# A change to a kernel

A Trainium2 kernel in raw Bass. Each change is traced through the code before it is run; then its result is given, and at the end why.

## The inputs

From the reference program:

~~~python
kernel_name = 'mk_flamingo_gated_d2_seqx_r4_8895c2'
~~~

The reference program's inputs, by name, type and shape:

~~~text
x: float32 [16, 128, 512]
ctx_2048: float32 [16, 128, 512]
g_xattn: float32 [2]
g_ffn: float32 [2]
L0_xattn_Wh: float32 [4, 128, 128]
L0_xattn_wg_w: float32 [512, 512]
L0_xattn_wo_w: float32 [512, 512]
L0_xattn_gn_gamma: float32 [512]
L0_xattn_gn_beta: float32 [512]
L0_ffn_gate_w: float32 [512, 8]
L0_ffn_w1: float32 [8, 512, 256]
L0_ffn_b1: float32 [8, 256]
L0_ffn_w2: float32 [8, 256, 512]
L0_ffn_b2: float32 [8, 512]
L0_ffn_shared_w1: float32 [512, 512]
L0_ffn_shared_b1: float32 [512]
L0_ffn_shared_w2: float32 [512, 512]
L0_ffn_shared_b2: float32 [512]
L1_xattn_ln_w: float32 [512]
L1_xattn_ln_b: float32 [512]
L1_xattn_wq: float32 [2048, 512]
L1_xattn_wq_scale: float32 []
L1_xattn_q_in_scale: float32 [512]
L1_xattn_wqx: float32 [2048, 512]
L1_xattn_wqx_scale: float32 []
L1_xattn_qx_in_scale: float32 [512]
L1_xattn_wk: float32 [1024, 512]
L1_xattn_wk_scale: float32 []
L1_xattn_k_in_scale: float32 [512]
L1_xattn_wv: float32 [1024, 512]
L1_xattn_wv_scale: float32 []
L1_xattn_v_in_scale: float32 [512]
L1_xattn_w_kv_x: float32 [2048, 512]
L1_xattn_qln_w: float32 [128]
L1_xattn_qln_b: float32 [128]
L1_xattn_kln_w: float32 [128]
L1_xattn_kln_b: float32 [128]
L1_xattn_qxln_w: float32 [128]
L1_xattn_qxln_b: float32 [128]
L1_xattn_kxln_w: float32 [128]
L1_xattn_kxln_b: float32 [128]
L1_xattn_wproj: float32 [512, 4096]
L1_xattn_proj_w_scale: float32 []
L1_xattn_proj_in_scale: float32 []
L1_xattn_proj_smooth: float32 [4096]
L1_ffn_W_up: float32 [512, 512]
L1_ffn_W_down: float32 [512, 512]
L1_ffn_W_gate: float32 [8, 512]
L1_ffn_W_expert: float32 [512, 512]
~~~

## The kernel

This version passes the check below. Parts that the changes do not touch are left out, as marked.

~~~python
import numpy as np
import concourse.bass as bass
from concourse import mybir
from contextlib import ExitStack, contextmanager
FP32 = mybir.dt.float32
F32R = mybir.dt.float32r
BF16 = mybir.dt.bfloat16
F16 = mybir.dt.float16
I16 = mybir.dt.int16
U32 = mybir.dt.uint32
ALU = mybir.AluOpType
ACT = mybir.ActivationFunctionType
AX = mybir.AxisListType
P = 128
B = 16
D = 512
KT = D // P
C = 4
J = B // C
# ... lines 20 to 26 left out
QH = 4
QG = 2
# ... lines 29 to 45 left out
def ramp(b):
    return bass.ds(b * P, P)
# ... lines 48 to 57 left out
def tile_statistics(nc, env, dve, stats, count, tiles, done=0):
# ... lines 59 to 63 left out
def three_products(nc, out, a_hi, a_lo, b_hi, b_lo, first, last):
    nc.tensor.matmul(out, a_hi, b_hi, start=first, stop=False)
    nc.tensor.matmul(out, a_hi, b_lo, start=False, stop=False)
    return nc.tensor.matmul(out, a_lo, b_hi, start=False, stop=last)
# ... lines 68 to 77 left out
        self.nc, self.env, self.rows, self.lo, self.hi, self.hs = nc, env, rows, lo, hi, hs
# ... lines 79 to 150 left out
    def at(self, i, delay):
        if not isinstance(i, int):
            return None
        n, rest = divmod(i - LATE_FIRST - delay, LATE_EVERY)
        return n if rest == 0 and 0 <= n < self.count else None
# ... lines 156 to 200 left out
class Retention:
# ... lines 202 to 205 left out
        self.nc, self.env = nc, env
        def at(name, kb, shape, dt=FP32):
            return mem.at("a_" + name, kb, shape, dt)
# ... lines 209 to 224 left out
        self.xn = [at(f"xn{i}", 112 + 8 * i, [P, J, D]) for i in range(2)]
        self.cT = [at(f"cT{i}", 128 + 8 * i, [P, J, KT, P]) for i in range(2)]
        self.pT = at("pT", 144, [P, KT, CW])
# ... lines 228 to 233 left out
    def sync(self, sp):
        env, dram = self.env, self.env.dram
# ... lines 236 to 249 left out
        for c in range(C):
            if c >= 2:
                sp.wait_ge(self.s_ps, c - 1)
# ... lines 253 to 258 left out
        nc, env = self.nc, self.env
# ... lines 260 to 266 left out
    def tensor(self, pe):
        nc, env = self.nc, self.env
        bank = env.bank
# ... lines 270 to 299 left out
        def scored(c):
# ... lines 301 to 308 left out
            last.then_inc(self.s_ps, 1)
# ... lines 310 to 325 left out
    def scalar(self, act):
        nc, env = self.nc, self.env
        bank = env.bank
# ... lines 329 to 337 left out
        nc.scalar.activation(env.gate_tanh[:], env.par[:, 0:4], ACT.Tanh).then_inc(self.tanh, 1)
# ... lines 339 to 346 left out
        for c in range(C):
            for h in range(KT):
                act.wait_ge(self.p_ps, c * KT + h + 1)
                if c:
                    act.wait_ge(self.s_ps, c)
                nc.scalar.activation(self.pT[:, h, :], bank[h][:], ACT.Copy).then_inc(self.p_sb, 1)
# ... lines 353 to 363 left out
    def vector(self, dve):
        nc, env = self.nc, self.env
        bank, v = env.bank, nc.vector
        def statistics(c):
            if c:
                dve.wait_ge(self.x_in[c], 16)
            else:
                for j in range(J):
                    dve.wait_ge(self.tile_in[j], 16)
                    v.bn_stats(env.st[:, j, :], env.x_res[:, j, :]).then_inc(self.stats, 1)
# ... lines 374 to 377 left out
        def normalise(c):
# ... lines 379 to 383 left out
            for j in range(J):
                t = c * J + j
                v.tensor_scalar(self.xn[c % 2][:, j, :], env.x_res[:, t, :], env.mv[:, t, 0:1], env.rstd[:, t:t + 1],
                                ALU.subtract, ALU.mult).then_inc(self.normed, 1)
# ... lines 388 to 394 left out
        def added(c):
            dve.wait_ge(self.s_ps, c + 1)
# ... lines 397 to 420 left out
        def half_constants():
# ... lines 422 to 438 left out
            v.tensor_tensor(env.k_w[:], env.col("head_wb", 2), env.sigma[:, 2:3], ALU.mult).then_inc(steps, 1)
# ... lines 440 to 446 left out
        v.tensor_tensor(self.m[1][:], bank[7][:].rearrange("p (h n) -> p h n", h=KT), self.m[0][:].bitcast(FP32),
                        ALU.subtract).then_inc(self.m_split, 1)
# ... lines 449 to 462 left out
        v.tensor_tensor(self.wo[1][:], self.wo_raw[:], self.wo[0][:].bitcast(FP32), ALU.subtract).then_inc(self.wo_lo, 1)
# ... lines 464 to 474 left out
class Values:
    A = ("u_ps", "u_sb", "o_ps", "o_in", "stat", "aggr", "eps_in", "root", "recip", "y_n", "t_ps", "y_T", "z_in", "hi_in",
         "lo_in", "out_ps", "x_in", "final")
    def __init__(self, nc, env, mem, sems, re, so):
        self.nc, self.env, self.re, self.so = nc, env, re, so
        def at(name, kb, shape, dt=FP32):
            return mem.at("v_" + name, kb, shape, dt)
        (self.u_ps, self.u_sb, self.o_ps, self.o_in, self.stat, self.aggr, self.eps_in, self.root, self.recip, self.y_n,
         self.t_ps, self.y_T, self.z_in, self.hi_in, self.lo_in, self.out_ps, self.x_in, self.final) = sems
# ... lines 484 to 488 left out
        self.st, self.mv = at("st", 157.25, [P, J, 6]), at("mv", 157.375, [P, J, 2])
# ... lines 490 to 514 left out
    def gpsimd(self, pool):
        so = self.so
        self.nc.gpsimd.memset(so.mhalf[:], -0.5).then_inc(so.ve_in, 1)
        pool.wait_ge(so.ve_in, 1)
# ... lines 519 to 525 left out
    def tensor(self, pe):
        nc, env, re, so = self.nc, self.env, self.re, self.so
        bank = env.bank
# ... lines 529 to 554 left out
        def turned(c):
            pe.wait_ge(self.y_n, c * J + J)
            for f in range(KT):
# ... lines 558 to 560 left out
                last.then_inc(self.t_ps, 1)
# ... lines 562 to 584 left out
    def scalar(self, act):
        nc, env = self.nc, self.env
        bank = env.bank
# ... lines 588 to 601 left out
        def turned(c):
            for f in range(KT):
                act.wait_ge(self.t_ps, c * KT + f + 1)
# ... lines 605 to 623 left out
    def vector(self, dve):
        nc, env, re, so = self.nc, self.env, self.re, self.so
        bank, v, st, mv = env.bank, nc.vector, self.st, self.mv
        def headed(c):
# ... lines 628 to 631 left out
            for j in range(J):
                v.bn_aggr(mv[:, j, :], st[:, j, :]).then_inc(self.aggr, 1)
            dve.wait_ge(self.aggr, c * J + J)
            v.tensor_scalar(self.va[:], mv[:, :, 1], GN_EPS, None, ALU.add).then_inc(self.eps_in, 1)
# ... lines 636 to 638 left out
            for j in range(J):
                if c:
                    dve.wait_ge(self.t_ps, c * KT)
                v.tensor_scalar(self.yn[:, j, :], self.o_sb[:, j, :], mv[:, j, 0:1], self.rs[:, j:j + 1],
                                ALU.subtract, ALU.mult).then_inc(self.y_n, 1)
        def turned(c):
# ... lines 645 to 651 left out
            for f in range(KT):
                dve.wait_ge(self.hi_in, c * KT + f + 1)
                v.tensor_tensor(self.z_lo[c % 2][:, f, :], self.z[:, f, :], self.z_hi[c % 2][:, f, :].bitcast(FP32),
                                ALU.subtract).then_inc(self.lo_in, 1)
        def projected(c):
            if c == 1:
                dve.wait_ge(self.y_n, C * J)
            if c == 2:
                dve.wait_ge(self.t_ps, C * KT)
                so.normalise(dve, 1, range(J))
            for j in range(J):
# ... lines 663 to 677 left out
                if c == 3 and j == 2:
                    dve.wait_ge(self.x_in, c * J + j + 1)
                    for t in range(c * J, c * J + J - 1):
                        v.bn_stats(env.st[:, t, :], env.x_res[:, t, :]).then_inc(self.final, 1)
# ... lines 682 to 712 left out
class Route:
# ... lines 714 to 719 left out
    def place(self, nc, ctx, mem):
        self.gT = mem.at("r_gT", 164, [P, CW], F32R)
        self.b2 = mem.at("r_b2", 166, [P, D], F32R)
        self.tok_in, self.word_in, self.b1_in, self.b2_in, self.gT_in = (
            ctx.enter_context(nc.semaphore("r_" + n)) for n in ("tok_in", "word_in", "b1_in", "b2_in", "gT_in"))
# ... lines 725 to 730 left out
class Sorting:
    N = SLOTS_N
    def __init__(self, nc, env, ctx, mem, xT, route, units):
        self.nc, self.env, self.xT, self.route, self.units = nc, env, xT, route, units
        at = [78.0]
        def sb(name, shape, dt=FP32):
            kb = at[0]
            at[0] += -(-int(np.prod(shape[1:])) // 8) * 32 / KB
            return mem.at("r_" + name, kb, shape, dt)
        self.xn = [mem.at(f"r_xn{c}", 88 + 8 * c, [P, J, D]) for c in range(C)]
# ... lines 741 to 767 left out
        (self.wg_in, self.wg_hi, self.wg_lo, self.normed, self.turned, self.hi_in, self.lo_in,
         self.lps, self.lsb, self.tps, self.lg_in, self.dif_in, self.e1_in, self.made, self.pad_in, self.scan_in, self.sort_ps,
         self.at_in, self.b2_raw_in, self.b2_hi_in, self.g_in, self.gtp, self.steps, self.gate_steps,
         self.ve_in, self.rs_in) = (
             ctx.enter_context(nc.semaphore("r_" + n)) for n in (
# ... lines 773 to 799 left out
    def row_factors(self, pool, c):
        nc, s = self.nc, slice(c * J, c * J + J)
        nc.gpsimd.tensor_scalar(self.ve[:], self.env.mv[:, s, 1], 1.0, LN_EPS, ALU.mult, ALU.add).then_inc(self.ve_in, 1)
        pool.wait_ge(self.ve_in, c + 2)
        nc.gpsimd.tensor_tensor(self.env.rstd[:, s], self.ve[:], self.mhalf[:], ALU.pow).then_inc(self.rs_in, 1)
# ... lines 805 to 816 left out
    def gate_low(self, pool):
        pool.wait_ge(self.wg_hi, 1)
        self.nc.gpsimd.tensor_tensor(self.wg[:, :, LOW:LOW + E], self.wg_raw[:, :, 0:E], self.wg[:, :, 0:E].bitcast(FP32),
                                     ALU.subtract).then_inc(self.wg_lo, 1)
    def normalise(self, dve, c, js):
        env = self.env
        dve.wait_ge(self.rs_in, c + 1)
        for j in js:
            t = c * J + j
            self.nc.vector.tensor_scalar(self.xn[c][:, j, :], env.x_res[:, t, :], env.mv[:, t, 0:1], env.rstd[:, t:t + 1],
                                         ALU.subtract, ALU.mult).then_inc(self.normed, 1)
# ... lines 828 to 839 left out
    def low(self, dve, c):
        for k in range(KT):
            dve.wait_ge(self.hi_in, c * KT + k + 1)
            self.nc.vector.tensor_tensor(self.xT[1][:, ck_lo(c, k)], self.env.bank[k][:],
                                         self.xT[0][:, ck(c, k)].bitcast(FP32), ALU.subtract).then_inc(self.lo_in, 1)
# ... lines 845 to 878 left out
        nc, env = self.nc, self.env
        bank, ident = env.bank, env.ident
# ... lines 881 to 915 left out
        nc, env = self.nc, self.env
# ... lines 917 to 921 left out
        nc, env = self.nc, self.env
# ... lines 923 to 937 left out
        nc, env = self.nc, self.env
        act.wait_ge(self.gtp, 1)
        nc.scalar.activation(self.route.gT[:], env.bank[7][:], ACT.Copy).then_inc(self.route.gT_in, 1)
    def vector(self, dve, sh):
        nc, env, route, N = self.nc, self.env, self.route, self.N
        v = nc.vector
        bank, cols, oh, eos = env.bank, self.cols, self.oh, self.eos
# ... lines 945 to 965 left out
        v.tensor_tensor(self.dif[:], self.top[:, :, 1], self.top[:, :, 0], ALU.subtract).then_inc(self.dif_in, 1)
# ... lines 967 to 996 left out
        v.tensor_tensor(self.begin[:], end, self.tiles[0][:, 4:], ALU.subtract).then_inc(steps, n_.one())
# ... lines 998 to 1048 left out
    def gates(self, dve):
        nc, env, route = self.nc, self.env, self.route
# ... lines 1051 to 1070 left out
        v.tensor_tensor(gpad[:, :, :, 2 * (E + 1):2 * (E + 1) + E], self.gsum[:].rearrange(spread, c=C), g_hi,
                        ALU.subtract).then_inc(self.g_in, 1)
        dve.wait_ge(self.b2_hi_in, 1)
        v.tensor_tensor(self.b2_lo[:], self.b2_raw[:], self.b2_hi[:].bitcast(FP32), ALU.subtract).then_inc(steps, n_.one())
# ... lines 1075 to 1090 left out
SLOTS = (80, 0, 16, 32, 48)
# ... lines 1092 to 1094 left out
    def at(self, name, kb, shape, dt=FP32):
        return self.nc.alloc_sbuf_tensor_at(name, shape, dt, offset=self.base + int(kb * KB))
class UnitWeights:
    def __init__(self, nc, env, ctx, mem):
        self.nc, self.env = nc, env
# ... lines 1100 to 1106 left out
        self.experts_in, self.raw_in0, self.raw_in1, self.hi_in, self.lo_in = (
            ctx.enter_context(nc.semaphore("u_" + n)) for n in ("experts_in", "raw_in0", "raw_in1", "hi_in", "lo_in"))
# ... lines 1109 to 1125 left out
class Routed:
# ... lines 1127 to 1129 left out
        self.nc, self.env, self.units, self.ready, self.route, self.so = nc, env, units, ready, route, sorting
# ... lines 1131 to 1184 left out
    def down(self, pe, s):
# ... lines 1186 to 1188 left out
        if s >= 2:
            pe.wait_ge(self.y_in, s - 1)
# ... lines 1191 to 1210 left out
    def scalar(self, act):
        nc, env = self.nc, self.env
# ... lines 1213 to 1228 left out
        def y_out(s):
# ... lines 1230 to 1232 left out
            nc.scalar.activation(self.y[s % 2][:], env.bank[6 + s % 2][:], ACT.Copy).then_inc(self.y_in, 1)
# ... lines 1234 to 1250 left out
        nc, env = self.nc, self.env
# ... lines 1252 to 1268 left out
    def sync(self, sp):
# ... lines 1270 to 1273 left out
        for s in range(SLOTS_N):
            sp.wait_ge(self.y_in, s + 1)
# ... lines 1276 to 1286 left out
class SharedAndQuantised:
    FS = 2 * HT
    def __init__(self, nc, env, ctx, mem, xT, units, hidden, ready, routed, n2, route, so):
        self.nc, self.env, self.xT, self.units, self.hid, self.ready, self.ro, self.route = (
            nc, env, xT, units, hidden, ready, routed, route)
# ... lines 1292 to 1294 left out
        self.xn = mem.at("z_xn", 136, [P, J, D])
# ... lines 1296 to 1301 left out
        (self.h_ps, self.h_in, self.lo_in, self.y_ps, self.x_in, self.stats, self.chain, self.n2_in, self.normed,
         self.turned, self.copied, self.y_in, self.clamped, self.whole, self.q_in, stored0, stored1) = (
             ctx.enter_context(nc.semaphore("z_" + n)) for n in (
# ... lines 1305 to 1325 left out
        nc, env = self.nc, self.env
        act.wait_ge(self.h_ps, self.FS)
        bank, bias = env.bank[self.FIRST_BANKS[f]], env.col("b1", 2 * E + f)
        nc.scalar.activation(self.h0[:, f, :], bank[:], ACT.Gelu, bias=bias)
        nc.scalar.activation(self.h0_hi[:, f, :], bank[:], ACT.Gelu, bias=bias).then_inc(self.h_in, 1)
    def first_low(self, dve, f):
        dve.wait_ge(self.h_in, f + 1)
        self.nc.vector.tensor_tensor(self.h0_lo[:, f, :], self.h0[:, f, :], self.h0_hi[:, f, :].bitcast(FP32),
                                     ALU.subtract).then_inc(self.lo_in, 1)
    def hidden(self, pe, c, fs):
        nc, env = self.nc, self.env
# ... lines 1337 to 1349 left out
        nc, env = self.nc, self.env
# ... lines 1351 to 1369 left out
    def turn(self, pe, c):
        nc, env = self.nc, self.env
        pe.wait_ge(self.normed, c * J + J)
        for k in range(KT):
            if c:
                pe.wait_ge(self.y_in, (c * KT - KT + k + 1) * 4)
            else:
                pe.wait_ge(self.ro.y_in, SLOTS_N)
# ... lines 1378 to 1393 left out
        nc, env = self.nc, self.env
# ... lines 1395 to 1401 left out
    def scaled(self, act, c, k, vs=range(4)):
        nc, env = self.nc, self.env
# ... lines 1404 to 1412 left out
        for v in vs:
            nc.scalar.activation(self.y[n % 2][:, v * CW:(v + 1) * CW], source, ACT.Identity,
                                 scale=env.qa[:, v * KT + k:v * KT + k + 1],
                                 bias=env.qb[:, v * KT + k:v * KT + k + 1]).then_inc(self.y_in, 1)
# ... lines 1417 to 1452 left out
        nc, env = self.nc, self.env
# ... lines 1454 to 1466 left out
    def low(self, dve, c, f):
# ... lines 1468 to 1470 left out
        nc.vector.tensor_tensor(self.hid.h_lo[u][:, i, :], self.hid.h[u][:, i, :],
                                self.hid.h_hi[u][:, i, :].bitcast(FP32), ALU.subtract).then_inc(self.lo_in, 1)
    def added(self, dve, c, j):
        nc, env = self.nc, self.env
# ... lines 1475 to 1477 left out
        nc.vector.scalar_tensor_tensor(env.x_res[:, t, :], env.bank[2 + j % 2][:], env.gate_tanh[:, 2:3],
                                       env.x_res[:, t, :], ALU.mult, ALU.add).then_inc(self.x_in, 1)
    def combine(self, dve, c, j):
        nc, env = self.nc, self.env
# ... lines 1482 to 1489 left out
    def statistics(self, dve, c, j):
        nc, env = self.nc, self.env
        t = c * J + j
        dve.wait_ge(self.x_in, t + 1)
        nc.vector.bn_stats(env.st[:, t, :], env.x_res[:, t, :]).then_inc(self.stats, 1)
        dve.wait_ge(self.stats, 2 * t + 1)
        nc.vector.bn_aggr(env.mv[:, t, :], env.st[:, t, :]).then_inc(self.stats, 1)
    def normalise(self, dve, c):
        nc, env = self.nc, self.env
# ... lines 1499 to 1501 left out
        for j in range(J):
            t = c * J + j
            nc.vector.tensor_scalar(self.xn[:, j, :], env.x_res[:, t, :], env.mv[:, t, 0:1], env.rstd[:, t:t + 1],
                                    ALU.subtract, ALU.mult).then_inc(self.normed, 1)
    def rounded(self, dve, c, k):
# ... lines 1507 to 1510 left out
        dve.wait_ge(self.y_in, n * 4 + 4)
# ... lines 1512 to 1571 left out
        nc, env = self.nc, self.env
# ... lines 1573 to 1580 left out
class Dense:
    STEPS = 7 + J
    def __init__(self, nc, env, ctx, mem, home, late, wp_in, a_ps, e_in, x_in, mhalf):
        self.nc, self.env, self.late = nc, env, late
        self.wp_in, self.a_ps, self.e_in, self.rows_in, self.mhalf = wp_in, a_ps, e_in, x_in, mhalf
        def at(name, kb, shape, dt=FP32):
            return mem.at("d_" + name, kb, shape, dt)
        kv, kvx, wq, wqx, spare = (SLOTS[h] for h in home)
        self.raw, self.w = {}, {}
        for name, hi, lo, n in (("gate1", 149, 147, P), ("up", spare, spare + 8, D), ("down", 139, 131, D),
                                ("expert", kv, kv + 8, D)):
            self.raw[name] = at("raw_" + name, lo, [P, KT, n])
# ... lines 1593 to 1599 stand in the diff
        self.dif, self.e1, self.s1, self.g0, self.g1, self.ve = (at(n, 159 + i / 16, [P, B]) for i, n in enumerate(
            ("dif", "e1", "s1", "g0", "g1", "ve")))
        (self.w_in, self.whi, self.wlo, self.stats, self.rstd_in, self.normed, self.turned, self.hi_in, self.lo_in,
         self.gate_ps, self.gate_out, self.gates, self.h_ps, self.hhi, self.hlo, self.rows_ps, self.added,
         self.out_in) = ctx.enter_context(cleared_semaphores(nc, ["d_" + n for n in (
             "w_in", "whi", "wlo", "stats", "rstd_in", "normed", "turned", "hi_in", "lo_in", "gate_ps", "gate_out", "gates",
             "h_ps", "hhi", "hlo", "rows_ps", "added", "out_in")]))
        self.n = {"up": 1, "down": 2, "gate1": 3, "expert": 4}
        self.bank = env.bank
# ... lines 1609 to 1620 left out
    def sync(self, sp):
# ... lines 1622 to 1624 left out
        for t in range(B):
            sp.wait_ge(self.added, self.shared_row(t))
            sp.dma_start(self.env.dram["out"][t], self.env.x_res[:, t, :]).then_inc(self.out_in, 16)
# ... lines 1628 to 1630 left out
        last = self.nc.scalar.activation(self.w[name][0][:, a:b, :], self.raw[name][:, a:b, :], ACT.Copy)
        if b == KT:
            last.then_inc(self.whi, 1)
    def low(self, dve, name, a, b):
# ... lines 1635 to 1637 left out
        if name == "gate1":
            self.nc.vector.tensor_tensor(hi[:, :, LOW:LOW + E], self.raw[name][:, :, 0:E], hi[:, :, 0:E].bitcast(FP32),
                                         ALU.subtract).then_inc(self.wlo, 1)
            return
        last = self.nc.vector.tensor_tensor(lo[:, a:b, :], self.raw[name][:, a:b, :], hi[:, a:b, :].bitcast(FP32),
                                            ALU.subtract)
        if b == KT:
            last.then_inc(self.wlo, 1)
    def statistics(self, dve, tiles):
        for t in tiles:
            dve.wait_ge(self.rows_in, 3 * B + t + 1)
            self.nc.vector.bn_stats(self.env.st[:, t, :], self.env.x_res[:, t, :]).then_inc(self.stats, 1)
    def aggregate(self, dve, c):
        dve.wait_ge(self.stats, c * 2 * J + J)
        for t in range(c * J, c * J + J):
            self.nc.vector.bn_aggr(self.env.mv[:, t, :], self.env.st[:, t, :]).then_inc(self.stats, 1)
    def rstd(self, pool, c):
        nc, env, s = self.nc, self.env, slice(c * J, c * J + J)
        pool.wait_ge(self.stats, c * 2 * J + 2 * J)
        nc.gpsimd.tensor_scalar(self.ve[:, s], env.mv[:, s, 1], 1.0, LN_EPS, ALU.mult, ALU.add).then_inc(self.rstd_in, 1)
        pool.wait_ge(self.rstd_in, 2 * c + 1)
        nc.gpsimd.tensor_tensor(env.rstd[:, s], self.ve[:, s], self.mhalf[:, 0:J], ALU.pow).then_inc(self.rstd_in, 1)
    def normalise(self, dve, c, js):
        env = self.env
        dve.wait_ge(self.rstd_in, 2 * c + 2)
        if c == 1:
            dve.wait_ge(self.a_ps, 2 * Q * B)
        if c >= 2:
# ... lines 1666 to 1672 stand in the diff
        for k in ks:
            if c * KT + k >= 2:
                pe.wait_ge(self.lo_in, c * KT + k - 1)
# ... lines 1676 to 1682 stand in the diff
        for k in ks:
            act.wait_ge(self.turned, c * KT + k + 1)
            self.nc.scalar.activation(self.hi[c][:, k, :], self.bank[2 + k % 2][:], ACT.Copy).then_inc(self.hi_in, 1)
    def x_lo(self, dve, c, ks):
        for k in ks:
            dve.wait_ge(self.hi_in, c * KT + k + 1)
            self.nc.vector.tensor_tensor(self.lo[c][:, k, :], self.bank[2 + k % 2][:], self.hi[c][:, k, :].bitcast(FP32),
                                         ALU.subtract).then_inc(self.lo_in, 1)
# ... lines 1691 to 1729 left out
    def turn_logits(self, pe, c):
# ... lines 1731 to 1733 left out
        for j in range(J):
            last = self.nc.tensor.matmul(self.bank[3][:, E * j:E * j + E], self.lgT[c % 2][:, ramp(j)], self.env.fold[:],
                                         start=True, stop=True)
        last.then_inc(self.gate_ps, 1)
    def best(self, dve, c):
# ... lines 1739 to 1746 left out
        v.tensor_tensor(self.dif[:, s], self.top[:, s, 1], self.top[:, s, 0], ALU.subtract).then_inc(self.gates, 1)
# ... lines 1748 to 1764 left out
    def up(self, pe, c, f):
        if c == 0 and f == 0:
            pe.wait_ge(self.wlo, self.n["up"])
            pe.wait_ge(self.lo_in, KT)
            pe.wait_ge(self.e_in, 3 * Q * B)
# ... lines 1770 to 1772 left out
        for k in range(KT):
            last = three_products(self.nc, self.bank[f % 2][:], w[0][:, k, ramp(f)], w[1][:, k, ramp(f)],
# ... lines 1775 to 1781 left out
    def h_low(self, dve, c, f):
        dve.wait_ge(self.hhi, c * KT + f + 1)
        self.nc.vector.scalar_tensor_tensor(self.h_lo[:, f, :], self.bank[f % 2][:], 0.0, self.h_hi[:, f, :].bitcast(FP32),
                                            ALU.max, ALU.subtract).then_inc(self.hlo, 1)
# ... lines 1786 to 1904 left out
def attention(nc, env, ctx, mem, ready, late, sh):
    n_ = "t_"
    def sb(name, kb, shape, dt=FP32):
        return mem.at(n_ + name, kb, shape, dt)
    NH = 2 * QH + 2 * QG
    KH = 2 * QH
    slots = [sb(f"slot{i}", kb, [P, 2, KT, D], F32R) for i, kb in enumerate(SLOTS)]
    halves16 = [sb(f"half{i}", kb, [P, 2, KT, D], F16) for i, kb in enumerate(SLOTS)]
    slots32 = [sb(f"raw{i}", kb, [P, 2, 4, D]) for i, kb in enumerate(SLOTS)]
    hn = sb("hn", 64, [P, NH, P])
    hT = sb("hT", 70, [P, NH, P])
    sc = sb("sc", 76, [P, KH, P])
# ... lines 1917 to 1924 stand in the diff
    c_hi = sb("c_hi", 164, [P, KT, P], F32R)
    c_lo = sb("c_lo", 166, [P, KT, P], F32R)
    cr0 = sb("cr0", 112, [P, KT, P])
    c0_hi = sb("c0_hi", 114, [P, KT, P], F32R)
    c0_lo = sb("c0_lo", 116, [P, KT, P], F32R)
# ... lines 1930 to 1941 stand in the diff
    b3 = [bank[i][:].rearrange("p (h n) -> p h n", n=P) for i in range(8)]
    M = Q * B
    FIRST, LOOPS = 3, 4
    KV, KVX, WQ_, WQX, SPARE = range(5)
    homes = [[1, 2, 4, 0, 3]]
    for _ in range(Q):
        kv, kvx, wq, wqx, spare = homes[-1]
        homes.append([spare, kv, kvx, wq, wqx])
    LAST_ROWS = (1, 3, 4, 5)
    ROW_PIECES = {1: range(0, 3), 2: range(3, 4), 3: range(4, 6), 4: range(6, 9), 5: range(9, 12), 6: range(12, 16)}
    de = Dense(nc, env, ctx, mem, homes[Q - 1], late, wp_in, a_ps, e_in, x_in, mhalf)
    def side(part):
        return slice((1 - part) * QH, (1 - part) * QH + QH)
# ... lines 1955 to 1968 left out
    def has(m):
        return not isinstance(m, int) or 0 <= m < M
    def later(m, first):
        return not isinstance(m, int) or m >= first
# ... lines 1973 to 2061 left out
    def gpsimd(pool):
        def context(m):
# ... lines 2064 to 2069 left out
            nc.gpsimd.tensor_tensor(c_lo[:], cr[:], c_hi[:].bitcast(FP32), ALU.subtract).then_inc(clo_in, 1)
        def rstd(m, part):
            lo, hi = ((KH, NH), (0, KH))[part]
            pool.wait_ge(red, m * 2 + part + 1)
            env.carry(pool)
            nc.gpsimd.tensor_scalar(ve[:, lo:hi], ss[:, lo:hi], 1.0 / P, LN_EPS, ALU.mult, ALU.add
                                    ).then_inc(ve_in, 1)
            pool.wait_ge(ve_in, m * 2 + part + 1)
            nc.gpsimd.tensor_tensor(rs[:, lo:hi], ve[:, lo:hi], mhalf[:, lo:hi], ALU.pow).then_inc(rs_in, 1)
        def step(i, par, quarter):
# ... lines 2080 to 2085 left out
            if has(i + 2):
                context(i + 2)
            if has(i + 1):
# ... lines 2089 to 2092 left out
        nc.gpsimd.tensor_tensor(c0_lo[:], cr0[:], c0_hi[:].bitcast(FP32), ALU.subtract).then_inc(clo_in, 1)
# ... lines 2094 to 2102 left out
    def tensor(pe):
# ... lines 2104 to 2111 left out
        def keys_values(m, par, quarter):
# ... lines 2113 to 2115 left out
            pe.wait_ge(xh_in[par], (m - par) * 8 + 16)
            if later(m, 1):
                pe.wait_ge(n_in, m * 4 - 3)
            else:
                pe.wait_ge(sh.x_in, C * J - 1)
            project(bank[2][:, 0:256], w, 256, 512, xh[par], 2)
            project(bank[2][:, 256:512], w, 0, 256, xh[par], 3).then_inc(a_ps, 1)
        def context_keys_values(m, quarter):
# ... lines 2124 to 2127 left out
            if later(m, 1):
                pe.wait_ge(n_in, m * 4 - 2)
            else:
                pe.wait_ge(sh.x_in, C * J)
            hi, lo = (c_hi, c_lo) if later(m, 1) else (c0_hi, c0_lo)
            for k in range(KT):
                last = three_products(nc, bank[3][:], hi[:, k, :], lo[:, k, :], w[0][:, k, :], w[1][:, k, :], k == 0,
                                      k == KT - 1)
            last.then_inc(a_ps, 1)
        def queries(m, par, quarter):
            if opens(m):
                pe.wait_ge(q_w, 16 * (m // B + 1))
            if later(m, 1):
                pe.wait_ge(e_in, m * 3 - 1)
            project(bank[0][:], halves(m, quarter, WQ_), 0, D, xh[par], 0).then_inc(b_ps, 1)
            if opens(m):
                pe.wait_ge(qx_w, 16 * (m // B + 1))
            if later(m, 1):
                pe.wait_ge(e_in, m * 3)
            project(bank[1][:], halves(m, quarter, WQX), 0, D, xh[par], 1).then_inc(b_ps, 1)
        def turn(m):
            if later(m, 1):
                pe.wait_ge(ex_in, m * 2 - 1)
            else:
                pe.wait_ge(sh.copied, KT)
            for part, (out, heads) in enumerate(((4, range(KH, NH)), (0, range(0, QH)), (1, range(QH, KH)))):
                pe.wait_ge(n_in, m * 4 + part + 2)
                for n, h in enumerate(heads):
                    last = nc.tensor.transpose(b3[out][:, n, :], hn[:, h, :], env.ident[:])
                last.then_inc(t_ps, 1)
        def scores(m):
            pe.wait_ge(e_in, m * 3 + 3)
            for part in range(2):
                if part and later(m, 1):
                    pe.wait_ge(ex_in, m * 2)
                if part and later(m, 3):
                    pe.wait_ge(x_in, m - 2)
                for h in range(QH):
                    last = nc.tensor.matmul(b3[4 + part][:, h, :], hT[:, (1 - part) * QH + h, :],
                                            hT[:, KH + (1 - part) * QG + h // 2, :], start=True, stop=True)
                last.then_inc(s_ps, 1)
        def turn_probs(m):
            for part in range(2):
                pe.wait_ge(pn_in, m * 2 + part + 1)
                if later(m, 1):
                    pe.wait_ge(y_in, m * 8 - 4 + 4 * part)
                for h in range(QH):
                    last = nc.tensor.transpose(b3[6 + part][:, h, :], sc[:, (1 - part) * QH + h, :], env.ident[:])
# ... lines 2176 to 2187 stand in the diff
                pe.wait_ge(wp_in, m // B * 2 + 2)
            pe.wait_ge(cq_in, m * 2 + 2)
            pe.wait_ge(ex_in, read)
            if later(m, 1):
                pe.wait_ge(x_in, m)
            for h in range(KH):
                last = nc.tensor.matmul(bank[5][:], cq[par][:, h, :], wp[:, h, :], start=h == 0, stop=h == KH - 1)
            last.then_inc(pj_ps, 1)
        def step(i, par, quarter):
            if has(i + 1):
                keys_values(i + 1, 1 - par, quarter)
                context_keys_values(i + 1, quarter)
            if has(i - 1):
                turn_probs(i - 1)
            if has(i - 3):
                output(i - 3, 1 - par, min(i, M) * 2 if isinstance(i, int) else i * 2, quarter)
            if has(i):
                turn(i)
            if has(i - 1):
                attend(i - 1, 1 - par)
            if has(i):
                scores(i)
            if has(i + 1):
                queries(i + 1, 1 - par, quarter)
        def last_steps():
            pe.wait_ge(n_in, M * 4 - 2)
# ... lines 2214 to 2240 left out
    def scalar(act):
# ... lines 2242 to 2259 left out
        def squares_a(m):
            if later(m, 1):
                act.wait_ge(red, m * 2 - 1)
            for part in range(2):
# ... lines 2264 to 2275 left out
                nc.scalar.activation(sqk[:, part * QG:part * QG + QG, :], b3[2 + part][:, 0:2, :], ACT.Square,
                                     scale=1.0 if part else env.sigma[:, 2:3]).then_inc(sqa_in, 1)
        def values(m, par):
            if later(m, 2):
                act.wait_ge(pv_ps, m * 2 - 2)
            for part in range(2):
                nc.scalar.activation(vv[par][:, part * QG:part * QG + QG, :], b3[2 + part][:, 2:4, :], ACT.Copy,
                                     scale=1.0 if part else env.sigma[:, 3:4]).then_inc(vcp_in, 1)
        def squares_b(m):
            for part in range(2):
                act.wait_ge(b_ps, m * 2 + part + 1)
                nc.scalar.activation(hn[:, part * QH:part * QH + QH, :], b3[part][:], ACT.Square,
                                     scale=env.sigma[:, part:part + 1]).then_inc(sqb_in, 1)
        def exps(m):
            if later(m, 1):
                act.wait_ge(pt_ps, m * 2)
            for part in range(2):
                act.wait_ge(mx_in, m * 2 + part + 1)
                for n in range(QH):
                    h = (1 - part) * QH + n
                    last = nc.scalar.activation(sc[:, h, :], b3[4 + part][:, n, :], ACT.Exp, bias=mx[:, h:h + 1],
                                                accum_out=sm[:, h:h + 1])
                last.then_inc(ex_in, 1)
        def probs_out(m):
            for part in range(2):
                act.wait_ge(pt_ps, m * 2 + part + 1)
                nc.scalar.activation(pT[:, side(part), :], b3[6 + part][:], ACT.Copy).then_inc(pt_in, 1)
        def heads_out(m):
# ... lines 2304 to 2312 left out
            act.wait_ge(t_ps, m * 3 + 1)
            nc.scalar.activation(hT[:, KH:KH + QG, :], b3[4][:, 0:2, :], ACT.Identity, scale=env.k_w[:],
                                 bias=env.col("head_wb", 3))
            nc.scalar.activation(hT[:, KH + QG:NH, :], b3[4][:, 2:4, :], ACT.Identity, scale=env.col("head_wb", 6),
                                 bias=env.col("head_wb", 7)).then_inc(e_in, 1)
            for part in range(2):
                act.wait_ge(t_ps, m * 3 + 2 + part)
                nc.scalar.activation(hT[:, part * QH:part * QH + QH, :], b3[part][:], ACT.Identity,
                                     scale=env.q_wb[:, 2 * part:2 * part + 1],
                                     bias=env.q_wb[:, 2 * part + 1:2 * part + 2]).then_inc(e_in, 1)
        def scaled_out(m, quarter):
            if later(m, 1):
                act.wait_ge(cq_in, m * 2)
            for part in range(2):
                act.wait_ge(pv_ps, m * 2 + part + 1)
                for h in range(QH):
                    n = quarter_of(m, quarter) * 8 + (1 - part) * QH + h
                    nc.scalar.activation(y[:, part, ramp(h)], b3[6 + part][:, h, :], ACT.Copy,
                                         scale=env.smooth8[:, n:n + 1]).then_inc(y_in, 1)
        def step(i, par, quarter):
            if has(i - 1):
                exps(i - 1)
            if has(i):
                squares_b(i)
            if has(i + 1):
                squares_a(i + 1)
            if has(i - 1):
                probs_out(i - 1)
            if has(i):
# ... lines 2342 to 2344 left out
            if has(i + 1):
                values(i + 1, 1 - par)
# ... lines 2347 to 2350 left out
            if has(i - 1):
# ... lines 2352 to 2381 left out
    def vector(dve):
        def sums_a(m):
            dve.wait_ge(sqa_in, m * 2 + 2)
            nc.vector.tensor_reduce(ss[:, KH:NH], sqk[:], op=ALU.add, axis=AX.X).then_inc(red, 1)
        def sums_b(m):
            dve.wait_ge(sqb_in, m * 2 + 2)
            nc.vector.tensor_reduce(ss[:, 0:KH], hn[:, 0:KH, :], op=ALU.add, axis=AX.X).then_inc(red, 1)
        def normalise(bk, lo, hi):
# ... lines 2390 to 2398 stand in the diff
            normalise(3, KH + QG, NH)
        def normalise_b(m):
            dve.wait_ge(rs_in, m * 2 + 2)
            normalise(0, 0, QH)
            normalise(1, QH, KH)
        def maxima(m):
            for part in range(2):
                dve.wait_ge(s_ps, m * 2 + part + 1)
                nc.vector.tensor_reduce(mx[:, side(part)], b3[4 + part][:], op=ALU.max, axis=AX.X, negate=True
                                        ).then_inc(mx_in, 1)
        def probabilities(m):
            for part in range(2):
                s = side(part)
                dve.wait_ge(ex_in, m * 2 + part + 1)
                nc.vector.reciprocal(ri[:, s], sm[:, s]).then_inc(sum_in, 1)
                dve.wait_ge(sum_in, m * 2 + part + 1)
                nc.vector.tensor_tensor(sc[:, s, :], sc[:, s, :], ri[:, s].unsqueeze(2).broadcast_to([P, QH, P]),
                                        ALU.mult).then_inc(pn_in, 1)
        def rounded(m, par, part):
            dve.wait_ge(y_in, m * 8 + 4 * part + 4)
            if later(m, 2):
                dve.wait_ge(pj_ps, m - 1)
            round_fp8(nc, dve, rnd, m * 4 + 2 * part, y[:, part, :],
                      cq[par][:, side(part), :].rearrange("p h n -> p (h n)")).then_inc(cq_in, 1)
        def residual(m, quarter):
            dve.wait_ge(pj_ps, m + 1)
            row = env.x_res[:, m % B if quarter is None else bass.ds(m - quarter * B, 1), :]
            product = bank[5][:] if quarter is None else bank[5][:].unsqueeze(1)
            nc.vector.scalar_tensor_tensor(row, product, env.coef[:, 1:2], row, ALU.mult, ALU.add).then_inc(x_in, 1)
        def step(i, par, quarter):
            opened, split = late.at(i, 0), late.at(i, 2)
            if has(i - 1):
# ... lines 2431 to 2437 left out
            if has(i) and later(i, 1):
                sums_b(i)
            if has(i - 2):
                rounded(i - 2, par, 0)
            if number(i) == M - 3:
                de.normalise(dve, 0, range(2))
            if number(i) == M - 2:
                de.normalise(dve, 0, range(2, J))
            if opened is not None:
                late.means(dve, opened)
                late.centre_heads(dve, opened, 0)
            if split is not None:
# ... lines 2450 to 2455 stand in the diff
                sh.rounded(dve, C - 2, KT - 1)
            if has(i - 2):
                rounded(i - 2, par, 1)
            if has(i - 3):
                residual(i - 3, quarter)
            if opened is not None:
                late.centre_heads(dve, opened, 1)
            if split is not None:
# ... lines 2464 to 2469 stand in the diff
        def last_steps():
            maxima(M - 2)
            de.normalise(dve, 1, range(J))
            probabilities(M - 2)
            sums_b(M - 1)
            de.x_lo(dve, 0, range(2))
# ... lines 2476 to 2481 stand in the diff
            maxima(M - 1)
            de.statistics(dve, (10, 11))
            de.aggregate(dve, 2)
            probabilities(M - 1)
            de.h_low(dve, 0, 0)
# ... lines 2487 to 2492 stand in the diff
            de.normalise(dve, 2, range(J))
            rounded(M - 1, 1 - M % 2, 0)
            de.h_low(dve, 0, 2)
            rounded(M - 1, 1 - M % 2, 1)
            residual(M - 2, None)
            de.low(dve, "expert", 0, KT)
            de.h_low(dve, 0, 3)
            de.x_lo(dve, 2, range(2))
            residual(M - 1, None)
            de.x_lo(dve, 2, range(2, KT))
            de.statistics(dve, (14, 15))
# ... lines 2504 to 2509 stand in the diff
        steps(dve, step)
        last_steps()
        de.vector(dve)
    return sync, gpsimd, tensor, scalar, vector
def sorted_to_attention(nc, env, xT, units, mem, hs, n2, route, so):
# ... lines 2515 to 2562 left out
def build(nc, dram):
    env = Env()
    env.dram = dram
    with ExitStack() as top:
        def sb(ctx, name, shape, dt=FP32):
            return ctx.enter_context(nc.sbuf_tensor(name, shape, dt))
        env.bank = [top.enter_context(nc.psum_tensor(f"bank{i}", [P, D], FP32)) for i in range(8)]
        env.x_res = top.enter_context(nc.sbuf_tensor("x_res", [P, B, D], FP32, side="right"))
# ... lines 2571 to 2575 left out
        env.par = sb(top, "par", [P, NPAR])
        env.ident = sb(top, "ident", [P, P])
        env.fold = sb(top, "fold", [P, E])
        env.gate_tanh = sb(top, "gate_tanh", [P, 4])
        env.st = sb(top, "st", [P, B, 6])
        env.mv = sb(top, "mv", [P, B, 2])
        env.rstd = sb(top, "rstd", [P, B])
        env.moe = sb(top, "moe", [P, B])
        env.col = lambda name, i: env.par[:, COLS[name][0] + i:COLS[name][0] + i + 1]
        env.cols = lambda name: env.par[:, COLS[name][0]:COLS[name][1]]
# ... lines 2586 to 2589 left out
        env.carry = carry
        env.qa = sb(top, "qa", [P, 4 * KT])
        env.qb = sb(top, "qb", [P, 4 * KT])
        env.wfac = sb(top, "wfac", [P, 4 * KT])
        env.smooth8 = sb(top, "smooth8", [P, Q * 8])
        env.coef = sb(top, "coef", [P, 2])
        env.q_wb = sb(top, "q_wb", [P, 4])
        env.k_w = sb(top, "k_w", [P, 1])
        env.sigma = sb(top, "sigma", [P, 4])
# ... lines 2599 to 2609 left out
def laid_out(i):
# ... lines 2611 to 2643 left out
    wq, wqx, wk, wv, wkv, wp = (i["L1_xattn_" + n] for n in ("wq", "wqx", "wk", "wv", "w_kv_x", "wproj"))
# ... lines 2645 to 2682 left out
~~~

## The check

Each version is built for the chip and then run in the instruction-level simulator with its race detector on. The run must end, and the outputs must be finite and agree with the reference within bounds. A version can fail by a data race, a semaphore race, a deadlock, NaN or inf, wrong values, a read of memory that it has not written, or a refusal by the build. The simulator fills memory that was never written with NaN and refuses most reads of bytes that still belong to an earlier tile. The race detector takes semaphore waits and drains, with what follows from them, as order. Queue order serves between TensorE's matmuls and transposes, except in the row-tile case below; on another engine it does not order a compute instruction's write after an earlier compute instruction's read, whatever the distance. It also counts as data races, when nothing orders them, two engines on one PSUM bank and 32-partition quadrant, reads included; two matmuls from different row tiles of one tiling mode into one bank and quadrant; and two Pool instructions in which different Q7 cores both read or both write the same 16 partitions, the cores being counted from each operand's start partition. A wait on an engine's compute instruction covers its earlier compute instructions. Most reads of SBUF or PSUM bytes last written under another tensor's name are refused, padding included.

## Change 1, to the kernel above

~~~diff
--- before.py
+++ after.py
@@ -1593,7 +1593,8 @@
             self.w[name] = [at(f"{name}_hi", hi, [P, KT, n], F32R), at(f"{name}_lo", lo, [P, KT, n], F32R)]
         self.hi, self.lo = ([at(f"xT_{n}{c}", kb + 8 * i, [P, KT, CW], F32R) for c, kb in enumerate((kvx, wq, wqx, 64))]
                             for i, n in enumerate(("hi", "lo")))
-        self.xn = [at(f"xn{i}", kb, [P, J, D]) for i, kb in enumerate((151, 160))]
+        even = at("xn0", 151, [P, J, D])
+        self.xn = [even, at("xn1", wqx + 8, [P, J, D]), even, at("xn3", 160, [P, J, D])]
         self.h_hi, self.h_lo = (at("h_" + n, 96 + 8 * i, [P, KT, CW], F32R) for i, n in enumerate(("hi", "lo")))
         self.lgT = [at(f"lgT{i}", 168 + 2 * i, [P, CW]) for i in range(2)]
         self.lg, self.top = (at(n, kb, [P, B, 8]) for n, kb in (("lg", 159.5), ("top", 172)))
@@ -1666,7 +1667,7 @@
             dve.wait_ge(self.turned, (c - 1) * KT)
         for j in js:
             t = c * J + j
-            self.nc.vector.tensor_scalar(self.xn[c % 2][:, j, :], env.x_res[:, t, :], env.mv[:, t, 0:1],
+            self.nc.vector.tensor_scalar(self.xn[c][:, j, :], env.x_res[:, t, :], env.mv[:, t, 0:1],
                                          env.rstd[:, t:t + 1], ALU.subtract, ALU.mult).then_inc(self.normed, 1)
     def turn(self, pe, c, ks):
         pe.wait_ge(self.normed, c * J + J)
@@ -1676,7 +1677,7 @@
             if c == 3 and k == 1:
                 pe.wait_ge(self.gates, 1)
             for j in range(J):
-                last = self.nc.tensor.transpose(self.bank[2 + k % 2][:, ramp(j)], self.xn[c % 2][:, j, ramp(k)],
+                last = self.nc.tensor.transpose(self.bank[2 + k % 2][:, ramp(j)], self.xn[c][:, j, ramp(k)],
                                                 self.env.ident[:])
             last.then_inc(self.turned, 1)
     def x_hi(self, act, c, ks):
@@ -1917,8 +1918,10 @@
     xh = [sb("xh0", 168, [P, KT, 4, P], F16), sb("xh1", 96, [P, KT, 4, P], F16)]
     cr = sb("cr", 104, [P, KT, P])
     sqk = sb("sqk", 106, [P, 2 * QG, P])
-    pT = sb("pT", 108, [P, KH, P])
-    vv = [sb(f"vv{i}", 112 + 2 * i, [P, 2 * QG, P]) for i in range(2)]
+    pT = sb("pT", 108, [P, KH, P], F32R)
+    pT_lo = sb("pT_lo", 100, [P, KH, P], F32R)
+    vv = [sb(f"vv{i}", 112 + 2 * i, [P, 2 * QG, P], F32R) for i in range(2)]
+    vv_lo = [sb(f"vv_lo{i}", 160 + 2 * i, [P, 2 * QG, P], F32R) for i in range(2)]
     y = sb("y", 116, [P, 2, QH * P], BF16)
     cq = [sb(f"cq{i}", 118 + 2 * i, [P, KH, P], F16) for i in range(2)]
     wp = sb("wp", 122, [P, 8, D], F16)
@@ -1930,12 +1933,12 @@
     ss, ve, mhalf, rs = (sb(n, 130 + i / 16, [P, NH]) for i, n in enumerate(("ss", "ve", "mhalf", "rs")))
     mx, sm, ri = (sb(n, 130.25 + i / 32, [P, KH]) for i, n in enumerate(("mx", "sm", "ri")))
     (cr_in, xh_in0, xh_in1, chi_in, clo_in, a_ps, b_ps, sqa_in, vcp_in, sqb_in,
-     red, ve_in, rs_in, n_in, t_ps, e_in, s_ps, mx_in, ex_in, sum_in, pn_in, pt_ps, pt_in, pv_ps, y_in,
+     red, ve_in, rs_in, n_in, t_ps, e_in, s_ps, mx_in, ex_in, sum_in, pn_in, pt_ps, pt_in, ptl_in, pv_ps, y_in,
      rnd, cq_in, pj_ps, x_in, half_in, wp_in, wraw_in, kv_w, kvx_w, q_w, qx_w) = (
          ctx.enter_context(cleared_semaphores(nc, [n_ + n for n in (
              "cr_in", "xh_in0", "xh_in1", "chi_in", "clo_in", "a_ps",
              "b_ps", "sqa_in", "vcp_in", "sqb_in", "red", "ve_in", "rs_in", "n_in", "t_ps", "e_in", "s_ps",
-             "mx_in", "ex_in", "sum_in", "pn_in", "pt_ps", "pt_in", "pv_ps", "y_in", "rnd", "cq_in",
+             "mx_in", "ex_in", "sum_in", "pn_in", "pt_ps", "pt_in", "ptl_in", "pv_ps", "y_in", "rnd", "cq_in",
              "pj_ps", "x_in", "half_in", "wp_in", "wraw_in", "kv_w", "kvx_w", "q_w", "qx_w")])))
     xh_in = (xh_in0, xh_in1)
     bank = env.bank
@@ -2176,12 +2179,11 @@
                 last.then_inc(pt_ps, 1)
         def attend(m, par):
             for part in range(2):
-                pe.wait_ge(pt_in, m * 2 + part + 1)
+                pe.wait_ge(ptl_in, m * 2 + part + 1)
                 for g in range(QG):
-                    h = (1 - part) * QH + 2 * g
-                    last = nc.tensor.matmul(bank[6 + part][:, g * 256:(g + 1) * 256],
-                                            vv[par][:, (1 - part) * QG + g, :], pT[:, h:h + 2, :],
-                                            start=True, stop=True)
+                    h, v = (1 - part) * QH + 2 * g, (1 - part) * QG + g
+                    last = three_products(nc, bank[6 + part][:, g * 256:(g + 1) * 256], vv[par][:, v, :],
+                                          vv_lo[par][:, v, :], pT[:, h:h + 2, :], pT_lo[:, h:h + 2, :], True, True)
                 last.then_inc(pv_ps, 1)
         def output(m, par, read, quarter):
             if opens(m):
@@ -2390,9 +2392,23 @@
             nc.vector.tensor_tensor(hn[:, lo:hi, :], b3[bk][:, 0:hi - lo, :],
                                     rs[:, lo:hi].unsqueeze(2).broadcast_to([P, hi - lo, P]),
                                     ALU.mult).then_inc(n_in, 1)
+        def values_low(m, par):
+            dve.wait_ge(vcp_in, m * 2 + 2)
+            if later(m, 2):
+                dve.wait_ge(pv_ps, m * 2 - 2)
+            nc.vector.scalar_tensor_tensor(vv_lo[par][:, 0:QG, :], b3[2][:, 2:4, :], env.sigma[:, 3:4],
+                                           vv[par][:, 0:QG, :].bitcast(FP32), ALU.mult, ALU.subtract)
+            nc.vector.tensor_tensor(vv_lo[par][:, QG:2 * QG, :], b3[3][:, 2:4, :],
+                                    vv[par][:, QG:2 * QG, :].bitcast(FP32), ALU.subtract)
+        def probs_low(m):
+            for part in range(2):
+                dve.wait_ge(pt_in, m * 2 + part + 1)
+                if part == 0 and later(m, 1):
+                    dve.wait_ge(pv_ps, m * 2)
+                nc.vector.tensor_tensor(pT_lo[:, side(part), :], b3[6 + part][:], pT[:, side(part), :].bitcast(FP32),
+                                        ALU.subtract).then_inc(ptl_in, 1)
         def normalise_a(m):
             dve.wait_ge(rs_in, m * 2 + 1)
-            dve.wait_ge(vcp_in, m * 2 + 2)
             if later(m, 1):
                 dve.wait_ge(t_ps, m * 3 - 2)
             normalise(2, KH, KH + QG)
@@ -2450,6 +2466,8 @@
                 late.lo_segs(dve, split, late.SEGS[2:4])
             if has(i):
                 normalise_b(i)
+            if has(i - 1):
+                probs_low(i - 1)
             if has(i + 1):
                 sums_a(i + 1)
             if not later(i, 1):
@@ -2464,6 +2482,7 @@
                 late.lo_plain(dve, split)
             de.after_residual(dve, number(i) - M)
             if has(i + 1):
+                values_low(i + 1, 1 - par)
                 normalise_a(i + 1)
             if number(i) - 1 in LAST_ROWS:
                 sh.rounded(dve, C - 1, LAST_ROWS.index(i - 1))
@@ -2476,6 +2495,7 @@
             rounded(M - 3, 1 - M % 2, 0)
             normalise_b(M - 1)
             de.x_lo(dve, 0, range(2, KT))
+            probs_low(M - 2)
             rounded(M - 3, 1 - M % 2, 1)
             residual(M - 4, None)
             de.x_lo(dve, 1, range(2))
@@ -2487,6 +2507,7 @@
             de.x_lo(dve, 1, range(2, KT))
             rounded(M - 2, M % 2, 0)
             de.h_low(dve, 0, 1)
+            probs_low(M - 1)
             rounded(M - 2, M % 2, 1)
             residual(M - 3, None)
             de.statistics(dve, (12, 13))
@@ -2504,6 +2525,7 @@
             de.aggregate(dve, 3)
         sh.normalise(dve, C - 1)
         sums_a(0)
+        values_low(0, 0)
         normalise_a(0)
         sums_b(0)
         sh.copy_last(dve)
~~~

### Trace

1. Hunks in order.
- `Dense.xn` becomes four entries: 0 and 2 share `xn0` at 151, `xn1` moves to `wqx + 8`, `xn3` is at 160.
- `normalise` and `turn` index `xn[c]`.
- `pT` and `vv` become F32R. New are `pT_lo` at 100 (4 KiB) and `vv_lo` at 160 and 162 (2 KiB each).
- Semaphore `ptl_in` is added to both lists at the same position.
- `attend` waits `ptl_in` and issues three products into banks 6 and 7.
- `values_low` (reads banks 2 and 3) and `probs_low` (reads banks 6 and 7) are added. The `vcp_in` wait leaves `normalise_a`.
- Calls are added in `step`, `last_steps` and before the loop.

2. Space around the new buffers. `xh1` is 4·4·128·2 = 4096 B, so 96..100. `pT_lo` is 8·128·4 = 4096 B, so 100..104, and `cr` starts at 104. `vv_lo` fills 160..164, and `c_hi` starts at 164. The printed attention tiles are disjoint. The placements of `late` and part of `sh` are left out.

3. Where does `xn1` land? `homes` goes [1,2,4,0,3], [3,1,2,4,0], [0,3,1,2,4], [4,0,3,1,2]. Taking Q = 4 (`statistics` uses `3 * B + t + 1` for the last rows), kv = 48, kvx = 80, wq = 32, wqx = 0 and spare = 16. `xn1` is at 8..16. The queries' weights are F16, 2·4·512·2 = 8 KiB, so the last `wqx` fills 0..8. `queries(M - 1)` may still run during `normalise(1)`, but it reads only the lower half. The slot's earlier F32R use was kvx in quarter 1, long finished, and `a_ps` at 128 covers it. No overlap there.

4. `xT_lo2` is also at 8..16. `x_lo(2, k)` waits `hi_in` ≥ 8+k+1. That ACT copy waits `turned` ≥ 9, and turn(2) follows turn(1) on TensorE, where matmuls complete in program order (the Trainium skill, "TensorE: Matmul & The Clock Gate"). So every read of `xn1` is finished. For `xn0`, c = 2 waits `turned` 4, as needed. `xn3` at 160 overlays `vv_lo`, `c_hi` and `c_lo`. Its statistics close only with `aggregate(dve, 3)` at the end of `last_steps`, after `residual(M - 1)` waited `pj_ps` M, which is behind the last attend. It closes.

5. `pT_lo` against `h_hi` at 96..104: f = 2 covers 100..102, which is `pT_lo` heads 0..3 (part 1). Can ACT write it before attend(M-1) part 1 reads? `h_lo` f = 2 at 108..110 already overlays `pT` heads 0..3, and DVE reaches `h_low(0, 2)` having waited only for `y_in` of part 0 and `hhi` 3. In the passing kernel the order behind part 1 must therefore come through ACT's f = 2 write, either by its wait on `h_ps` or by ACT's earlier `pv_ps` wait. Either puts the `h_hi` write behind attend as well. The same reasoning serves f = 3.

6. `values_low(m)`. It waits `vcp_in` 2m+2, so ACT's reads of banks 2 and 3 and writes of `vv` are done. `vv_lo[par]` was last read by attend(m-2), whose `pv_ps` is 2m-2, exactly the wait. For m = 0 and 1 there is no prior reader. Each operation has one PSUM tensor input and one SBUF input. The part with `sigma[:, 3:4]` matches ACT's scale for bank 2, and bank 3 is unscaled in both. The two writes carry no increment; `ptl_in` on a later DVE instruction covers them. Every `normalise_a` call has `values_low` before it, so the removed `vcp_in` wait is kept. The next `keys_values` waits `n_in`, which follows these reads of the banks.

7. `probs_low(m)`. `pt_in` 2m+part+1 puts the ACT read before the DVE read of the same bank. Attend overwrites that bank only after `ptl_in` 2m+part+1: 1 and 2 for m = 0, 11 and 12 for m = 5, 127 and 128 for m = 63. `pT_lo` reuse waits `pv_ps` 2m = attend(m-1). Could ACT overwrite `pT` or `vv` during the DVE read? `probs_out(m+1)` waits `pt_ps`, which follows attend(m) and hence its `ptl_in` wait. `values(m+2)` waits `pv_ps` 2m+2, likewise behind `values_low(m)`. Both close.

8. Products: stationary is `vv` and `vv_lo` [128,128], moving is `pT` and `pT_lo` of 256 columns, all F32R written by ACT or DVE. g = 0 finishes before g = 1's start clears the bank's bits. The Trainium skill ("PSUM — Partial Sum Buffer") says only bits are cleared, so g = 0's sums stay. The dropped lo·lo term is tiny.

9. Is there a cycle in steady state? At step i TensorE does turn_probs(i-1), output(i-3), turn(i), attend(i-1). DVE does normalise_b(i), probs_low(i-1), then later residual(i-3) and values_low(i+1). Turn(i) needs normalise_b(i), before `probs_low`. Probs_low(i-1) needs ACT's probs_out(i-1), behind squares_a(i+1). That needs `red` 2i+1 and, from TensorE, keys_values(i+1), which precedes turn_probs. values_low(i+1) waits `pv_ps` 2i = attend(i-1), whose `ptl_in` was already supplied by the same DVE step. No cycle, including i = 1.

10. The tail. probs_low(M-2) follows `x_lo(dve, 0, range(2, KT))`, so attend(M-2) now depends on Dense turn(0) k = 2, 3. probs_low(M-1) follows `h_low(dve, 0, 1)`, so attend(M-1) depends on up(0, 1). If TensorE issued those after the attends, it would hang; its tail order is left out. Turn(0) can start once `n_in` reaches M*4-2, the first wait of TensorE's `last_steps`, which suits an early position. up(0, 1) needs only banks 0 and 1 freed by `e_in` 3M. No printed line forms the cycle.

11. Forecast: every new dependency that is printed closes. The riskiest access is the write of `pT_lo` and `vv_lo` against readers two tiles back, closed by the `pv_ps` waits at 2m and 2m-2. The remaining doubt is the TensorE tail order and unprinted tenants at 100..104 and 160..164. A pass is expected, with deadlock as the chief alternative.

Verdict before the run: it passes the check (chance of passing: 76 in 100).

### Result

The version passed the check. It also gave the right result on a Trainium2 chip.

## Why change 1 passed

A near version failed with a data race:

~~~text
RaceCondition: Single-core race (core 0)
WRITE(d_xn1_2161) without proper synchronization with prior op WRITE(t_vv_lo1_2123) which is DVE instruction #2185, but this WRITE is only synchronized with DVE instructions through #2181.
[cut]
~~~

From that version to this one:

~~~diff
--- before.py
+++ after.py
@@ -1594,5 +1594,6 @@
         self.hi, self.lo = ([at(f"xT_{n}{c}", kb + 8 * i, [P, KT, CW], F32R) for c, kb in enumerate((kvx, wq, wqx, 64))]
                             for i, n in enumerate(("hi", "lo")))
-        self.xn = [at(f"xn{i}", kb, [P, J, D]) for i, kb in enumerate((151, 160))]
+        even = at("xn0", 151, [P, J, D])
+        self.xn = [even, at("xn1", wqx + 8, [P, J, D]), even, at("xn3", 160, [P, J, D])]
         self.h_hi, self.h_lo = (at("h_" + n, 96 + 8 * i, [P, KT, CW], F32R) for i, n in enumerate(("hi", "lo")))
         self.lgT = [at(f"lgT{i}", 168 + 2 * i, [P, CW]) for i in range(2)]
@@ -1667,5 +1668,5 @@
         for j in js:
             t = c * J + j
-            self.nc.vector.tensor_scalar(self.xn[c % 2][:, j, :], env.x_res[:, t, :], env.mv[:, t, 0:1],
+            self.nc.vector.tensor_scalar(self.xn[c][:, j, :], env.x_res[:, t, :], env.mv[:, t, 0:1],
                                          env.rstd[:, t:t + 1], ALU.subtract, ALU.mult).then_inc(self.normed, 1)
     def turn(self, pe, c, ks):
@@ -1677,5 +1678,5 @@
                 pe.wait_ge(self.gates, 1)
             for j in range(J):
-                last = self.nc.tensor.transpose(self.bank[2 + k % 2][:, ramp(j)], self.xn[c % 2][:, j, ramp(k)],
+                last = self.nc.tensor.transpose(self.bank[2 + k % 2][:, ramp(j)], self.xn[c][:, j, ramp(k)],
                                                 self.env.ident[:])
             last.then_inc(self.turned, 1)
~~~

The weak point is kilobytes 160 to 164, where the change puts `vv_lo`. In the near version `d_xn1` also stood at 160 and spanned 160..168, so it covered `t_vv_lo1` at 162..164. `last_steps` calls `de.normalise(dve, 1, range(J))` right after `maxima(M - 2)`. `values_low(M - 1, ...)`, with M - 1 = 63 and parity 1, has already written `vv_lo[1]`, and attend(63) has not yet read it. The message names that write pair; that it is tile 63's write is likely. `dve.wait_ge(self.a_ps, 2 * Q * B)` protected the old kernel, where only `c_hi` and `c_lo` stood at 164..168. It covers the key/value matmuls, not the later `vv_lo` use.

`at("xn1", wqx + 8, ...)` moves the early tile to 8..16. There `lo[2]` comes later, behind `turned` 9, hence behind turn(1).

`xn3` keeps 160, but its rows need `aggregate(dve, 3)`, issued after `residual(M - 1)` has waited `pj_ps` 64. `xn[c]` in both the writer and the transposes selects these tiles.

The deciding rule, from the stated check, is that queue order on VectorE does not serve. Without the move, tile 63's values would also be overwritten before use (not run).

The trace in hindsight. The forecast was right. Steps 3 and 4 decided it: `xn1` at 8..16, `xn3` only after `pj_ps` 64.
Step 2 is false: "The printed attention tiles are disjoint". `cr0` and `vv0` both stand at 112, `c0_hi` and `vv1` at 114, `c0_lo` and `y` at 116.
Step 10 is false: "up(0, 1) needs only banks 0 and 1 freed". up(0, 0), ahead of it, also waits `wlo` and `lo_in` 4.
Step 11 is false where it puts the readers of both buffers "two tiles back": that holds for `vv_lo` (`pv_ps` 2m-2), but `pT_lo` was last read by attend(m-1), one tile back (`pv_ps` 2m), as step 7 says.
Step 3's lower half rests on the left-out `halves`, step 5 on unprinted waits of the passing kernel, step 10 on TensorE's tail. The result settles the doubts about that tail and about other tenants at 100..104 and 160..164.

To carry over. When a change puts a new buffer into bytes that a later phase reuses, find that phase's first write and check that its waits cover the last use of the new buffer, not just of the old tenants.
